# A change to a kernel

A Trainium2 kernel in Tile for eight cores. Each change is traced through the code before it is run; then its result is given, and at the end why.

## The inputs

From the reference program:

~~~python
kernel_name = 'mk_seq_preln_d1_jaxref_r8_53ecdb'
~~~

The reference program's inputs, by name, type and shape, before any split over the cores:

~~~text
L0_attn_input_states: bfloat16 [2, 512, 512]
L0_attn_in_proj_w: bfloat16 [18560, 512]
L0_attn_conv_w: bfloat16 [10240, 1, 4]
L0_attn_conv_b: bfloat16 [10240]
L0_attn_dt_bias: bfloat16 [128]
L0_attn_A_log: bfloat16 [128]
L0_attn_D: bfloat16 [128]
L0_attn_norm_w: bfloat16 [8192]
L0_attn_out_w: bfloat16 [512, 8192]
L0_ffn_w1: bfloat16 [1376, 512]
L0_ffn_w3: bfloat16 [1376, 512]
L0_ffn_w2: bfloat16 [512, 1376]
L0_ffn_lora_A1: bfloat16 [16, 512]
L0_ffn_lora_B1: bfloat16 [1376, 16]
L0_ffn_lora_A3: bfloat16 [16, 512]
L0_ffn_lora_B3: bfloat16 [1376, 16]
L0_ffn_lora_A2: bfloat16 [16, 1376]
L0_ffn_lora_B2: bfloat16 [512, 16]
~~~

## The kernel

This version passes the check below.

~~~python
import concourse.bass as bass
from concourse import mybir
from concourse.masks import make_identity
AF = mybir.ActivationFunctionType
ALU = mybir.AluOpType
BF = mybir.dt.bfloat16
F32 = mybir.dt.float32
GROUP = [list(range(8))]
ALL = ("core_a", "core_b", "hbm")
EPS = 1e-5
def input_shard_spec():
    return {
        "L0_attn_dt_bias": (ALL,),
        "L0_attn_A_log": (ALL,),
        "L0_attn_D": (ALL,),
        "L0_attn_norm_w": (ALL,),
        "L0_attn_out_w": (None, ALL),
    }
def kernel(tc, ins, outs):
    nc = tc.nc
    ins = {k: v[:] for k, v in ins.items()}
    V, S, G, PE, SY = nc.vector, nc.scalar, nc.gpsimd, nc.tensor, nc.sync
    x = ins["L0_attn_input_states"]
    w_in = ins["L0_attn_in_proj_w"]
    conv_w = ins["L0_attn_conv_w"]
    conv_b = ins["L0_attn_conv_b"]
    out = outs[0]
    pid = nc.partition_id()
    with (
        tc.sbuf_pool(name="const", bufs=1) as cp,
        tc.sbuf_pool(name="work", bufs=2) as wp,
        tc.psum_pool(name="psum", bufs=1) as pp,
    ):
        def one(name):
            return pp.tile([128, 512], F32, tag="one", bufs=4, name=name)
        def big(name):
            return pp.tile([128, 1024], F32, tag="big", bufs=2, name=name)
        S.preload_act_table_set("natural_log_exp_and_others")
        x_sb = cp.tile([128, 8, 512], BF, name="x_sb", tag="xp")
        xr = x.rearrange("b (a p) f -> p (b a) f", p=128)
        wdtT = cp.tile([128, 4, 16], BF, name="wdtT")
        wbcT = cp.tile([128, 4, 256], BF, name="wbcT")
        wxT = cp.tile([128, 4, 1024], BF, name="wxT", tag="wx")
        wgT = cp.tile([128, 4, 1024], BF, name="wgT", tag="wg")
        wdn = cp.tile([16, 512], BF, name="wdn")
        owT = cp.tile([128, 8, 512], BF, name="owT")
        cw = cp.tile([128, 10, 4], BF, name="cw")
        alog = cp.tile([128, 16], BF, name="alog")
        dtb = cp.tile([128, 16], BF, name="dtb")
        dsk = cp.tile([128, 16], BF, name="dsk")
        cbb = cp.tile([128, 10], BF, name="cbb")
        nw = cp.tile([128, 8], BF, name="nw")
        def load_x(q):
            SY.dma_start(out=x_sb[:, 2 * q:2 * q + 2, :], in_=xr[:, 2 * q:2 * q + 2, :])
        def load_wx(q):
            SY.dma_start_transpose(out=wxT[:, :, 512 * q:512 * q + 512],
                                   in_=w_in[bass.ds(8192 + pid * 1024 + 512 * q, 512), :])
        SY.dma_start(out=x_sb[:, 0, :], in_=xr[:, 0, :])
        SY.dma_start(out=x_sb[:, 1, :], in_=xr[:, 1, :])
        load_x(1)
        load_wx(0)
        load_x(2)
        load_x(3)
        load_wx(1)
        ident = cp.tile([128, 128], BF, name="ident")
        make_identity(nc, ident[:])
        ones = cp.tile([128, 128], BF, name="ones")
        V.memset(ones[:], 1.0)
        mhalf = cp.tile([128, 8], F32, name="mhalf")
        V.memset(mhalf[:], -0.5)
        epsc = cp.tile([128, 1], F32, name="epsc")
        V.memset(epsc[:], EPS)
        tri = cp.tile([128, 128], BF, name="tri")
        G.affine_select(out=tri[:], in_=ones[:], compare_op=ALU.is_ge, fill=0.0, base=0,
                        pattern=[[1, 128]], channel_multiplier=-1)
        tgt = cp.tile([128, 128], BF, name="tgt")
        G.affine_select(out=tgt[:], in_=ones[:], compare_op=ALU.is_gt, fill=0.0, base=0,
                        pattern=[[-1, 128]], channel_multiplier=1)
        G.dma_start(out=wdn[:], in_=w_in[bass.ds(18432 + pid * 16, 16), :])
        for hh in range(2):
            G.dma_start(out=cw[:, 8 + hh, :], in_=conv_w[bass.ds(8192 + 1024 * hh + pid * 128, 128), 0, :])
        G.dma_start(out=cw[:, 0:8, :],
                    in_=conv_w[bass.ds(pid * 1024, 1024), 0, :].rearrange("(j p) k -> p j k", p=128))
        G.dma_start(out=dtb[:], in_=ins["L0_attn_dt_bias"].unsqueeze(0).to_broadcast([128, 16]))
        G.dma_start(out=alog[:], in_=ins["L0_attn_A_log"].unsqueeze(0).to_broadcast([128, 16]))
        for q in range(2):
            SY.dma_start_transpose(out=wbcT[:, :, 128 * q:128 * q + 128],
                                   in_=w_in[bass.ds(16384 + 1024 * q + pid * 128, 128), :])
        SY.dma_start(out=cbb[:, 0:8], in_=conv_b[bass.ds(pid * 1024, 1024)].rearrange("(j p) -> p j", p=128))
        for hh in range(2):
            SY.dma_start(out=cbb[:, 8 + hh:9 + hh], in_=conv_b[bass.ds(8192 + 1024 * hh + pid * 128, 128)].unsqueeze(1))
        SY.dma_start(out=nw[:], in_=ins["L0_attn_norm_w"].rearrange("(j p) -> p j", p=128))
        SY.dma_start(out=dsk[:], in_=ins["L0_attn_D"].unsqueeze(0).to_broadcast([128, 16]))
        SY.dma_start_transpose(out=wgT[:], in_=w_in[bass.ds(pid * 1024, 1024), :])
        SY.dma_start_transpose(out=owT[:], in_=ins["L0_attn_out_w"])
        w1T = cp.tile([128, 4, 1376], BF, name="w1T")
        w3T = cp.tile([128, 4, 1376], BF, name="w3T")
        aT = cp.tile([128, 4, 64], BF, name="aT")
        a2T = cp.tile([128, 11, 16], BF, name="a2T")
        bnat = cp.tile([128, 11, 64], BF, name="bnat")
        b2nat = cp.tile([128, 4, 16], BF, name="b2nat")
        xown = [cp.tile([64, 512], BF, name=f"xown{b}") for b in range(2)]
        def load_ffn_a():
            SY.dma_start_transpose(out=w1T[:], in_=ins["L0_ffn_w1"])
            SY.dma_start_transpose(out=w3T[:], in_=ins["L0_ffn_w3"])
            SY.dma_start_transpose(out=aT[:, :, 0:16], in_=ins["L0_ffn_lora_A1"])
            SY.dma_start_transpose(out=aT[:, :, 32:48], in_=ins["L0_ffn_lora_A3"])
            SY.dma_start_transpose(out=a2T[:, 0:10, :], in_=ins["L0_ffn_lora_A2"][:, 0:1280])
            SY.dma_start_transpose(out=a2T[:, 10:11, :], in_=ins["L0_ffn_lora_A2"][:, 1248:1376])
            G.memset(a2T[0:32, 10, :], 0.0)
        def load_ffn_b():
            w2T = cp.tile([128, 11, 512], BF, name="w2T", tag="w2")
            SY.dma_start_transpose(out=w2T[:, 0:10, :], in_=ins["L0_ffn_w2"][:, 0:1280])
            SY.dma_start_transpose(out=w2T[:, 10:11, :], in_=ins["L0_ffn_w2"][:, 1248:1376])
            G.memset(w2T[0:32, 10, :], 0.0)
            for c0, nm in ((0, "L0_ffn_lora_B1"), (32, "L0_ffn_lora_B3")):
                SY.dma_start(out=bnat[:, 0:10, c0:c0 + 16], in_=ins[nm][0:1280, :].rearrange("(t p) r -> p t r", p=128))
                SY.dma_start(out=bnat[:, 10, c0:c0 + 16], in_=ins[nm][1248:1376, :])
            SY.dma_start(out=b2nat[:], in_=ins["L0_ffn_lora_B2"].rearrange("(t p) r -> p t r", p=128))
            for b in range(2):
                for c in range(4):
                    SY.dma_start(out=xown[b][16 * c:16 * c + 16, :], in_=x[b, bass.ds(128 * c + pid * 16, 16), :])
            return w2T
        rx = cp.tile([128, 3, 2048], BF, name="rx", tag="w2")
        zero = cp.tile([128, 512], BF, name="zero", tag="mine0")
        V.memset(zero[:], 0.0)
        rx2 = cp.tile([128, 2048], BF, name="rx2", tag="part0")
        trix = rx[:, 0, :].rearrange("p (t h) -> p t h", h=16)
        V.tensor_copy(trix, tri[:].unsqueeze(2).to_broadcast([128, 128, 16]))
        diag = cp.tile([128, 24, 128], BF, name="diag")
        V.memset(aT[:], 0.0)
        V.memset(bnat[:], 0.0)
        cwf = cp.tile([128, 40], F32, name="cwf")
        cbf = cp.tile([128, 10], F32, name="cbf")
        nwf = cp.tile([128, 8], F32, name="nwf")
        xnT = cp.tile([128, 4, 1024], BF, name="xnT", tag="xnT")
        mv = cp.tile([128, 8, 2], F32, name="mv")
        rs = cp.tile([128, 8], F32, name="rs")
        def ln1(q):
            sl = slice(2 * q, 2 * q + 2)
            sts = []
            for i in (2 * q, 2 * q + 1):
                st = wp.tile([128, 6], F32, name="st")
                V.bn_stats(out=st[:], in_=x_sb[:, i, :])
                sts.append(st)
            for i, st in zip((2 * q, 2 * q + 1), sts):
                V.bn_aggr(out=mv[:, i, :], in_=st[:])
            S.activation(rs[:, sl], mv[:, sl, 1], AF.Ln, bias=epsc[:, 0:1])
            S.activation(rs[:, sl], rs[:, sl], AF.Exp, scale=-0.5)
        def ln1b(q):
            xn = wp.tile([128, 2, 512], BF, name="xn", tag="xdt")
            for z, i in enumerate((2 * q, 2 * q + 1)):
                V.tensor_scalar(xn[:, z, :], x_sb[:, i, :], mv[:, i, 0:1], rs[:, i:i + 1], ALU.subtract, ALU.mult)
            for z, i in enumerate((2 * q, 2 * q + 1)):
                pt = pp.tile([128, 1024], BF, tag="one", bufs=4, name="ptx")
                for k in range(4):
                    PE.transpose(pt[:, 128 * k:128 * k + 128], xn[:, z, 128 * k:128 * k + 128], ident[:])
                S.copy(xnT[:, :, 128 * i:128 * i + 128], pt[:, 0:512].rearrange("p (k t) -> p k t", k=4))
        E_ = mybir.EngineType
        region = tc.manual_schedule(engines={E_.PE, E_.DVE, E_.Activation, E_.Pool})
        region.__enter__()
        pre = [cp.tile([128, 10, 516], BF, name=f"pre{b}", tag=f"pre{b}") for b in range(2)]
        for b in range(2):
            V.memset(pre[b][:, :, 0:3], 0.0)
        G.tensor_copy(cwf[:], cw[:].rearrange("p j k -> p (j k)"))
        for j in range(32, 40):
            G.tensor_scalar(diag[:, j - 16, :], ident[:], cwf[:, j:j + 1], None, ALU.mult)
        G.tensor_copy(cbf[:], cbb[:])
        G.tensor_copy(nwf[:], nw[:])
        for j in range(8):
            for k in (2, 3):
                G.tensor_scalar(diag[:, 2 * j + k - 2, :], ident[:], cwf[:, 4 * j + k:4 * j + k + 1], None, ALU.mult)
        pw = one("pwarm")
        for i in range(13):
            PE.matmul(pw[:], ones[:], zero[:], start=True, stop=True)
        ln1(0)
        ln1(1)
        ln1b(0)
        ln1b(1)
        ptd = pp.tile([128, 1024], BF, tag="one", bufs=4, name="ptd")
        for k in range(4):
            PE.transpose(ptd[:, 16 * k:16 * k + 16], wdn[:, 128 * k:128 * k + 128], ident[0:16, 0:16])
        S.copy(wdtT[:].rearrange("p k h -> p (k h)"), ptd[:, 0:64])
        def proj(b, j, act=False):
            ps = one("pproj")
            for k in range(4):
                lhsT = wxT[:, k, 128 * j:128 * j + 128] if j < 8 else wbcT[:, k, 128 * (j - 8):128 * (j - 7)]
                PE.matmul(ps[:], lhsT, xnT[:, k, 512 * b:512 * b + 512], start=(k == 0), stop=(k == 3))
            if act:
                S.copy(pre[b][:, j, 3:515], ps[:])
            else:
                V.tensor_copy(pre[b][:, j, 3:515], ps[:])
        ln1(2)
        ln1(3)
        proj(0, 0)
        proj(0, 1)
        ln1b(2)
        proj(0, 2)
        ln1b(3)
        proj(0, 3)
        pdt = one("pdt")
        proj(0, 4)
        for i in range(8):
            for k in range(4):
                PE.matmul(pdt[:, 16 * i:16 * i + 16], xnT[:, k, 128 * i:128 * i + 128], wdtT[:, k, :],
                          start=(k == 0), stop=(k == 3))
        v = cp.tile([128, 8, 16], F32, name="v")
        na = cp.tile([128, 8, 16], F32, name="na")
        dt = cp.tile([128, 8, 16], F32, name="dt")
        dtbf = cp.tile([128, 8, 16], BF, name="dtbf")
        aexp = cp.tile([128, 16], F32, name="aexp")
        dA = cp.tile([128, 8, 16], F32, name="dA")
        dAh = cp.tile([128, 8, 16], BF, name="dAh")
        dAl = cp.tile([128, 8, 16], BF, name="dAl")
        S.activation(aexp[:], alog[:], AF.Exp)
        V.tensor_tensor(v[:], pdt[:, 0:128].rearrange("p (c h) -> p c h", c=8),
                        dtb[:].unsqueeze(1).to_broadcast([128, 8, 16]), ALU.add)
        V.scalar_tensor_tensor(na[:], v[:], -1.0, v[:], ALU.mult, ALU.min)
        S.activation(na[:], na[:], AF.Exp)
        S.activation(na[:], na[:], AF.Ln, bias=1.0)
        V.scalar_tensor_tensor(dt[:], v[:], 0.0, na[:], ALU.max, ALU.add)
        V.scalar_tensor_tensor(dA[:], dt[:], -1.0, aexp[:].unsqueeze(1).to_broadcast([128, 8, 16]),
                               ALU.mult, ALU.mult)
        V.tensor_copy(dAh[:], dA[:])
        dec = cp.tile([128, 3, 128], F32, name="dec")
        ecum = dec[:, 0, :].rearrange("p (c h) -> p c h", c=8)
        wst = cp.tile([128, 8, 16], BF, name="wst")
        cdec = cp.tile([128, 8, 16], BF, name="cdec")
        def decays():
            pcu = one("pcu")
            for m, lt in enumerate((tri, tgt, ones)):
                for z, d in enumerate((dAh, dAl)):
                    PE.matmul(pcu[:, 128 * m:128 * m + 128], lt[:], d[:].rearrange("p c h -> p (c h)"),
                              start=(z == 0), stop=(z == 1))
            S.activation(dec[:].rearrange("p m f -> p (m f)"), pcu[:, 0:384], AF.Exp)
        def decays2():
            V.tensor_tensor(wst[:], dec[:, 1, :].rearrange("p (c h) -> p c h", c=8), dt[:], ALU.mult)
            V.tensor_copy(cdec[:], dec[:, 2, :].rearrange("p (c h) -> p c h", c=8))
        L = cp.tile([128, 8, 16, 128], BF, name="L")
        Rs = {}
        def mk_R(c):
            R = (rx2[:] if c % 3 == 2 else rx[:, 1 + c % 3, :]).rearrange("p (t h) -> p t h", h=16)
            eng = G if c in (4, 7) else V
            eng.tensor_tensor(R, trix, dAh[:, c, :].unsqueeze(1).to_broadcast([128, 128, 16]), ALU.mult)
            Rs[c] = R
        def diff(c, q):
            R = Rs[c]
            pd = one("pd")
            PE.matmul(pd[:], tgt[:], R[:, 32 * q:32 * q + 32, :].rearrange("p t h -> p (t h)"),
                      start=True, stop=True)
            S.activation(L[:, c, :, 32 * q:32 * q + 32].rearrange("p h t -> p t h"),
                         pd[:].rearrange("p (t h) -> p t h", h=16), AF.Exp)
        bT = cp.tile([64, 11, 128], BF, name="bT")
        b2T = cp.tile([16, 512], BF, name="b2T")
        st_ = {}
        tc_ = {}
        def conv_t(b, j, pool=False):
            if j == 0:
                tc_[b] = cp.tile([128, 8, 512], BF, name=f"ct{b}", tag=("xp", "wx")[b])
            t1 = wp.tile([128, 512], BF, name="t1", tag="xw")
            if pool:
                G.tensor_scalar(t1[:], pre[b][:, j, 1:513], cwf[:, 4 * j + 1:4 * j + 2], None, ALU.mult)
            else:
                S.activation(t1[:], pre[b][:, j, 1:513], AF.Copy, scale=cwf[:, 4 * j + 1:4 * j + 2])
            V.tensor_scalar(tc_[b][:, j, :], pre[b][:, j, 0:512], cwf[:, 4 * j:4 * j + 1], cbf[:, j:j + 1],
                            ALU.mult, ALU.add)
            V.tensor_tensor(tc_[b][:, j, :], tc_[b][:, j, :], t1[:], ALU.add)
        def conv_bc(b):
            for m, nm in ((0, "BT"), (1, "CT")):
                t = cp.tile([128, 512], BF, name=f"{nm}{b}")
                ps = one("pbc")
                for k in range(4):
                    PE.matmul(ps[:], diag[:, 16 + 4 * m + k, :], pre[b][:, 8 + m, k:k + 512],
                              start=(k == 0), stop=(k == 3))
                S.activation(t[:], ps[:], AF.Silu, bias=cbf[:, 8 + m:9 + m])
                st_[nm, b] = t
        def bc2(b):
            bn = cp.tile([128, 4, 128], BF, name=f"Bn{b}")
            gm = cp.tile([128, 4, 128], BF, name=f"gm{b}")
            BT, CT = st_["BT", b], st_["CT", b]
            pt = pp.tile([128, 1024], BF, tag="one", bufs=4, name="ptb")
            for c in range(4):
                PE.transpose(pt[:, 128 * c:128 * c + 128], BT[:, 128 * c:128 * c + 128], ident[:])
            V.tensor_copy(bn[:].rearrange("p c n -> p (c n)"), pt[:, 0:512])
            pG = one("pG")
            for c in range(4):
                tsl = slice(128 * c, 128 * c + 128)
                PE.matmul(pG[:, tsl], BT[:, tsl], CT[:, tsl], start=True, stop=True)
            V.tensor_tensor(gm[:], pG[:].rearrange("p (c t) -> p c t", c=4),
                            tri[:].unsqueeze(1).to_broadcast([128, 4, 128]), ALU.mult)
            st_["Bn", b], st_["gm", b] = bn, gm
        def conv_x(i):
            b, c = divmod(i, 4)
            xt = wp.tile([128, 64, 16], BF, name="xt", bufs=2)
            for hf in range(2):
                ps = one("pcv")
                for jj in range(4):
                    j = 4 * hf + jj
                    o = ps[:, 128 * jj:128 * jj + 128]
                    PE.matmul(o, tc_[b][:, j, 128 * c:128 * c + 128], ident[:], start=(jj == 0), stop=False,
                              skip_group_check=True)
                    for k in (2, 3):
                        PE.matmul(o, pre[b][:, j, 128 * c + k:128 * c + k + 128], diag[:, 2 * j + k - 2, :],
                                  start=False, stop=(k == 3), skip_group_check=True)
                S.activation(xt[:, :, 8 * hf:8 * hf + 8].rearrange("p q h -> p h q"),
                             ps[:].rearrange("p (h q) -> p h q", h=8), AF.Silu)
            st_["xt", i] = xt
        def gate(i, hf):
            if hf == 0:
                st_["sg", i] = wp.tile([128, 1024], BF, name="sg", bufs=3)
            sg = st_["sg", i]
            ps = one("pg")
            for k in range(4):
                PE.matmul(ps[:], xnT[:, k, 128 * i:128 * i + 128], wgT[:, k, 512 * hf:512 * hf + 512],
                          start=(k == 0), stop=(k == 3))
            S.activation(sg[:, 512 * hf:512 * hf + 512], ps[:], AF.Silu)
        def hb(ap):
            return ap.unsqueeze(1).to_broadcast([128, 64, 16])
        def h3(ap):
            return ap.rearrange("p (h q) -> p h q", h=16)
        def prep_v(i):
            b, c = divmod(i, 4)
            V.tensor_tensor(L[:, i], L[:, i], st_["gm", b][:, c, :].unsqueeze(1).to_broadcast([128, 16, 128]),
                            ALU.mult)
            xdt = wp.tile([128, 64, 16], BF, name="xdt")
            V.tensor_tensor(xdt[:], st_["xt", i][:], hb(dtbf[:, i, :]), ALU.mult)
            st_["xdt", i] = xdt
        def prep_g(i):
            xt = st_["xt", i]
            if i % 4 < 3:
                xw = wp.tile([128, 64, 16], BF, name="xw")
                (V if i == 0 else G).tensor_tensor(xw[:], xt[:], hb(wst[:, i, :]), ALU.mult)
                st_["xw", i] = xw
            xd = wp.tile([128, 16, 64], BF, name="xd")
            G.tensor_tensor(xd[:], xt[:].rearrange("p q h -> p h q"),
                            dsk[:].unsqueeze(2).to_broadcast([128, 16, 64]), ALU.mult)
            st_["xd", i] = xd
        def core_pe(i):
            b, c = divmod(i, 4)
            tsl = slice(128 * c, 128 * c + 128)
            if c > 0:
                if c < 3:
                    st_["sn", i] = wp.tile([128, 1024], BF, name="sn")
                    G.tensor_tensor(h3(st_["sn", i][:]), h3(st_["S", b][:]),
                                    cdec[:, i, :].unsqueeze(2).to_broadcast([128, 16, 64]), ALU.mult)
                pi = big("pi")
                for hf in range(2):
                    PE.matmul(pi[:, 512 * hf:512 * hf + 512], st_["CT", b][:, tsl],
                              st_["S", b][:, 512 * hf:512 * hf + 512], start=True, stop=True)
                z = wp.tile([128, 1024], BF, name="z", bufs=1)
                V.tensor_tensor(h3(z[:]), h3(pi[:]), ecum[:, i, :].unsqueeze(2).to_broadcast([128, 16, 64]), ALU.mult)
                st_["z", i] = z
            py = big("py")
            M, xdt = L[:, i], st_["xdt", i]
            for h in range(16):
                PE.matmul(py[:, 64 * h:64 * h + 64], M[:, h, :], xdt[:, :, h], start=True, stop=True)
            xd = st_["xd", i][:].rearrange("p h q -> p (h q)")
            if c > 0:
                V.tensor_tensor(st_["z", i][:], st_["z", i][:], xd, ALU.add)
                xd = st_["z", i][:]
            y = L[:, i, 0:8, :].rearrange("p h t -> p (h t)")
            V.tensor_tensor(y, py[:], xd, ALU.add)
            V.tensor_tensor(y, y, st_["sg", i][:], ALU.mult)
            st_["g", i] = y
            if c < 3:
                sn = st_["sn", i] if c > 0 else wp.tile([128, 1024], BF, name="sn")
                for hf in range(2):
                    ps = one("pst")
                    PE.matmul(ps[:], st_["Bn", b][:, c, :],
                              st_["xw", i][:, :, 8 * hf:8 * hf + 8].rearrange("p q h -> p h q"),
                              start=True, stop=True)
                    hs = slice(512 * hf, 512 * hf + 512)
                    if c > 0:
                        V.tensor_tensor(sn[:, hs], ps[:], sn[:, hs], ALU.add)
                    else:
                        S.copy(sn[:, hs], ps[:])
                st_["S", b] = sn
        def tr_g(i):
            g = st_["g", i]
            ss = wp.tile([128, 2], F32, name="ss")
            pt = pp.tile([128, 1024], BF, tag="one", bufs=4, name="ptg")
            for j in range(8):
                PE.transpose(pt[:, 128 * j:128 * j + 128], g[:, 128 * j:128 * j + 128], ident[:])
            gT = L[:, i, 8:16, :].rearrange("p h t -> p (h t)")
            S.copy(gT, pt[:])
            S.activation(st_["sg", i][:], g, AF.Square, accum_out=ss[:, 0:1])
            V.tensor_scalar(ss[:, 1:2], ss[:, 0:1], 1.0 / 1024, EPS, ALU.mult, ALU.add)
            G.tensor_tensor(ss[:, 1:2], ss[:, 1:2], mhalf[:, 0:1], ALU.pow)
            st_["gT", i], st_["ss", i] = gT, ss
        def outproj(i):
            b, c = divmod(i, 4)
            gT, ss = st_["gT", i], st_["ss", i]
            po = one("po")
            for j in range(8):
                PE.matmul(po[:], gT[:, 128 * j:128 * j + 128], owT[:, j, :], start=(j == 0), stop=(j == 7))
            if i == 4:
                part[1] = cp.tile([128, 4, 512], BF, name="part1", tag="xp")
            S.activation(part[b][:, c, :], po[:], AF.Copy, scale=ss[:, 1:2])
        part = [cp.tile([128, 4, 512], BF, name="part0", tag="part0"), None]
        recv, every = [None, None], [None, None]
        mine = [cp.tile([64, 512], BF, name=f"mine{b}", tag=f"mine{b}") for b in range(2)]
        def exchange(b):
            recv[b] = cp.tile([64, 8, 512], BF, name=f"recv{b}", tag=("pre0", "xnT")[b])
            with tc.collective(replica_groups=GROUP, shared_outs=[recv[b][:]], sems=1) as cc:
                (rsem,) = cc.sems
                inc = cc.remote_dma_broadcast_einops(recv[b][:], part[b][:], remote_sem=rsem,
                                                     rearrange="R (S a) c f -> S (c a) R f",
                                                     sizes={"S": 8})
                cc.wait_inc(rsem, inc, acquire=[recv[b][:]])
        def lora_prep():
            pt = pp.tile([128, 1024], BF, tag="one", bufs=4, name="ptl")
            for t in range(8):
                PE.transpose(pt[0:64, 128 * t:128 * t + 128], bnat[:, t, :], ident[:])
            V.tensor_copy(bT[:, 0:8, :].rearrange("p t f -> p (t f)"), pt[0:64, :])
            pt = pp.tile([128, 1024], BF, tag="one", bufs=4, name="ptl")
            for t in range(3):
                PE.transpose(pt[0:64, 128 * t:128 * t + 128], bnat[:, 8 + t, :], ident[:])
            for t in range(4):
                PE.transpose(pt[0:16, 384 + 128 * t:512 + 128 * t], b2nat[:, t, :], ident[:])
            V.tensor_copy(bT[:, 8:11, :].rearrange("p t f -> p (t f)"), pt[0:64, 0:384])
            V.tensor_scalar(b2T[:], pt[0:16, 384:896], 2.0, None, ALU.mult)
        def ffn_a1(b):
            N = 64
            r = recv[b]
            ps = one("pr")
            PE.matmul(ps[0:N, :], ident[0:N, 0:N], xown[b][:], start=True, stop=False)
            for q in range(8):
                PE.matmul(ps[0:N, :], ident[0:N, 0:N], r[:, q, :], start=False, stop=(q == 7))
            x1 = wp.tile([N, 512], F32, name="x1")
            S.copy(x1[:], ps[0:N, :])
            st = wp.tile([N, 6], F32, name="st2")
            m2 = wp.tile([N, 4], F32, name="m2")
            V.bn_stats(out=st[:], in_=ps[0:N, :])
            V.bn_aggr(out=m2[:, 0:2], in_=st[:])
            V.tensor_scalar(m2[:, 2:3], m2[:, 1:2], EPS, None, ALU.add)
            G.tensor_tensor(m2[:, 3:4], m2[:, 2:3], mhalf[0:N, 0:1], ALU.pow)
            xn = wp.tile([N, 512], BF, name="xn2", bufs=1)
            V.tensor_scalar(xn[:], ps[0:N, :], m2[:, 0:1], m2[:, 3:4], ALU.subtract, ALU.mult)
            st_["xn2", b], st_["x1", b] = xn, x1
        def ffn_a2(b):
            N = 64
            xn = st_["xn2", b]
            pt = pp.tile([128, 1024], BF, tag="one", bufs=4, name="pt2")
            for k in range(4):
                PE.transpose(pt[:, N * k:N * k + N], xn[:, 128 * k:128 * k + 128], ident[0:N, 0:N])
            xT = wp.tile([128, 4, N], BF, name="xT2")
            st_["xT", b] = xT
            V.tensor_copy(xT[:].rearrange("p k t -> p (k t)"), pt[:, 0:4 * N])
        def ffn_low(b):
            N = 64
            xT = st_["xT", b]
            pl = one("pl")
            for k in range(4):
                PE.matmul(pl[0:64, 0:N], aT[:, k, :], xT[:, k, :], start=(k == 0), stop=(k == 3))
            low = wp.tile([64, N], BF, name="low")
            V.tensor_scalar(low[:], pl[0:64, 0:N], 2.0, None, ALU.mult)
            st_["low", b] = low
            st_["gT2", b] = wp.tile([128, 11, N], BF, name="gT2")
        def ffn_h(b, g0, g1):
            N = 64
            xT, low, gT = st_["xT", b], st_["low", b], st_["gT2", b]
            n = g1 - g0
            ph = {}
            for nm, wT, r0 in (("h1", w1T, 0), ("h3", w3T, 32)):
                ph[nm] = one("p" + nm)
                for t in range(g0, g1):
                    f0 = 128 * t if t < 10 else 1248
                    o = ph[nm][:, N * (t - g0):N * (t - g0) + N]
                    for k in range(4):
                        PE.matmul(o, wT[:, k, f0:f0 + 128], xT[:, k, :], start=(k == 0 and t == g0), stop=False,
                                  skip_group_check=True)
                for t in range(g0, g1):
                    o = ph[nm][:, N * (t - g0):N * (t - g0) + N]
                    PE.matmul(o, bT[r0:r0 + 16, t, :], low[r0:r0 + 16, :], start=False, stop=True,
                              skip_group_check=True)
            sl = wp.tile([128, 8 * N], BF, name="sl", bufs=1)
            S.activation(sl[:, 0:n * N], ph["h1"][:, 0:n * N], AF.Silu)
            V.tensor_tensor(gT[:, g0:g1, :].rearrange("p t f -> p (t f)"), ph["h3"][:, 0:n * N],
                            sl[:, 0:n * N], ALU.mult)
        def ffn_w2(b, g0, g1):
            N = 64
            gT, x1 = st_["gT2", b], st_["x1", b]
            if g0 == 0:
                st_["pb", b] = big("p2")
            p2, pl2 = st_["pb", b][:, 0:512], st_["pb", b][:, 512:1024]
            for t in range(g0, g1):
                PE.matmul(pl2[0:16, 0:N], a2T[:, t, :], gT[:, t, :], start=(t == 0), stop=(t == 10))
            for t in range(g0, g1):
                PE.matmul(p2[0:N, :], gT[:, t, :], w2T[:, t, :], start=(t == 0), stop=False)
            if g1 == 11:
                low2 = wp.tile([16, N], BF, name="low2")
                V.tensor_copy(low2[:], pl2[0:16, 0:N])
                PE.matmul(p2[0:N, :], low2[:], b2T[:], start=False, stop=True)
                V.tensor_tensor(mine[b][:], p2[0:N, :], x1[:], ALU.add)
        def gather(b):
            every[b] = cp.tile([64, 8, 512], BF, name=f"every{b}", tag=("wg", "wx")[b])
            with tc.collective(replica_groups=GROUP, shared_outs=[every[b][:]], sems=1) as cc:
                (rsem,) = cc.sems
                inc = cc.remote_dma_broadcast_einops(every[b][:], mine[b][:], remote_sem=rsem,
                                                     repeat="R p f -> S p R f")
                cc.wait_inc(rsem, inc, acquire=[every[b][:]])
            for c in range(4):
                SY.dma_start(out=out[b, 128 * c:128 * c + 128, :].rearrange("(r a) f -> a r f", r=8),
                             in_=every[b][16 * c:16 * c + 16, :, :])
        mk_R(0)
        proj(0, 5, True)
        proj(0, 6, True)
        proj(0, 7)
        V.tensor_tensor(dAl[:], dA[:], dAh[:], ALU.subtract)
        mk_R(1)
        order = [(0, j) for j in (8, 9)] + [(1, j) for j in range(10)]
        ts = [(0, j) for j in range(8)]
        conv_t(*ts.pop(0), pool=True)
        conv_t(*ts.pop(0), pool=True)
        for c in range(8):
            for q in range(4):
                diff(c, q)
                if q % 2 == 1 and order:
                    b, j = order.pop(0)
                    proj(b, j, act=(c >= 3 and q == 1))
                if q == 2 and ts and c >= 1:
                    conv_t(*ts.pop(0), pool=(c not in (3, 5)))
            if c + 3 < 8:
                mk_R(c + 3)
            if c == 0:
                decays()
                mk_R(2)
                V.tensor_copy(dtbf[:], dt[:])
            if c == 1:
                decays2()
            if c >= 4:
                for j in (2 * c - 8, 2 * c - 7):
                    V.tensor_scalar(owT[:, j, :], owT[:, j, :], nwf[:, j:j + 1], None, ALU.mult)
        while ts:
            conv_t(*ts.pop(0))
        region.__exit__(None, None, None)
        load_ffn_a()
        w2T = load_ffn_b()
        conv_bc(0)
        conv_x(0)
        bc2(0)
        gate(0, 0)
        prep_g(0)
        prep_v(0)
        gate(0, 1)
        for i in range(8):
            core_pe(i)
            if i < 7:
                if i == 2:
                    conv_bc(1)
                conv_x(i + 1)
                if i == 2:
                    bc2(1)
                prep_g(i + 1)
                prep_v(i + 1)
                gate(i + 1, 0)
                if i < 2:
                    for j in range(4 * i, 4 * i + 4):
                        conv_t(1, j)
                tr_g(i)
                if i == 5:
                    ffn_a2(0)
                gate(i + 1, 1)
                outproj(i)
                if i == 3:
                    exchange(0)
                    lora_prep()
                if i == 4:
                    ffn_a1(0)
                if i == 5:
                    ffn_low(0)
            else:
                ffn_h(0, 0, 8)
                tr_g(i)
                ffn_h(0, 8, 11)
                outproj(i)
                exchange(1)
                ffn_w2(0, 0, 6)
        ffn_a1(1)
        ffn_w2(0, 6, 11)
        gather(0)
        ffn_a2(1)
        ffn_low(1)
        ffn_h(1, 0, 6)
        ffn_h(1, 6, 11)
        ffn_w2(1, 0, 6)
        ffn_w2(1, 6, 11)
        gather(1)
~~~

## The check

Each version is built for the chip and then run in the instruction-level simulator with its race detector on. The run must end, and the outputs must be finite and agree with the reference within bounds. A version can fail by a data race, a semaphore race, a deadlock, NaN or inf, wrong values, a read of memory that it has not written, or a refusal by the build. The simulator fills memory that was never written with NaN and refuses most reads of bytes that still belong to an earlier tile. Tile gives a tile its slot at its first write; tiles of one tag take their slots in the order in which the code first writes them, while other ready work may be reordered; a deadlock over slots is found when the kernel is built. The race detector takes semaphore waits and drains, with what follows from them, as order. Queue order serves between TensorE's matmuls and transposes, except in the row-tile case below; on another engine it does not order a compute instruction's write after an earlier compute instruction's read, whatever the distance. It also counts as data races, when nothing orders them, two engines on one PSUM bank and 32-partition quadrant, reads included; two matmuls from different row tiles of one tiling mode into one bank and quadrant; and two Pool instructions in which different Q7 cores both read or both write the same 16 partitions, the cores being counted from each operand's start partition. A wait on an engine's compute instruction covers its earlier compute instructions. Most reads of SBUF or PSUM bytes last written under another tensor's name are refused, padding included.

## Change 1, to the kernel above

~~~diff
--- before.py
+++ after.py
@@ -99,7 +99,9 @@
         a2T = cp.tile([128, 11, 16], BF, name="a2T")
         bnat = cp.tile([128, 11, 64], BF, name="bnat")
         b2nat = cp.tile([128, 4, 16], BF, name="b2nat")
-        xown = [cp.tile([64, 512], BF, name=f"xown{b}") for b in range(2)]
+        SEG = [[0, 1, 2, 3], [4, 5, 6], [7]]
+        xown = [cp.tile([16 * len(sg), 512], BF, name=f"xown{z}") for z, sg in enumerate(SEG)]
+        sel = cp.tile([128, 4, 64], BF, name="sel")
         def load_ffn_a():
             SY.dma_start_transpose(out=w1T[:], in_=ins["L0_ffn_w1"])
             SY.dma_start_transpose(out=w3T[:], in_=ins["L0_ffn_w3"])
@@ -117,19 +119,25 @@
                 SY.dma_start(out=bnat[:, 0:10, c0:c0 + 16], in_=ins[nm][0:1280, :].rearrange("(t p) r -> p t r", p=128))
                 SY.dma_start(out=bnat[:, 10, c0:c0 + 16], in_=ins[nm][1248:1376, :])
             SY.dma_start(out=b2nat[:], in_=ins["L0_ffn_lora_B2"].rearrange("(t p) r -> p t r", p=128))
-            for b in range(2):
-                for c in range(4):
-                    SY.dma_start(out=xown[b][16 * c:16 * c + 16, :], in_=x[b, bass.ds(128 * c + pid * 16, 16), :])
+            for z, sg in enumerate(SEG):
+                for e, i in enumerate(sg):
+                    b, c = divmod(i, 4)
+                    SY.dma_start(out=xown[z][16 * e:16 * e + 16, :], in_=x[b, bass.ds(128 * c + pid * 16, 16), :])
             return w2T
         rx = cp.tile([128, 3, 2048], BF, name="rx", tag="w2")
         zero = cp.tile([128, 512], BF, name="zero", tag="mine0")
         V.memset(zero[:], 0.0)
         rx2 = cp.tile([128, 2048], BF, name="rx2", tag="part0")
         trix = rx[:, 0, :].rearrange("p (t h) -> p t h", h=16)
-        V.tensor_copy(trix, tri[:].unsqueeze(2).to_broadcast([128, 128, 16]))
         diag = cp.tile([128, 24, 128], BF, name="diag")
         V.memset(aT[:], 0.0)
         V.memset(bnat[:], 0.0)
+        G.memset(sel[:], 0.0)
+        for c in range(4):
+            G.tensor_copy(sel[:, c, 16 * c:16 * c + 16], ident[:, 0:16])
+            for r in range(1, 8):
+                G.tensor_tensor(sel[:, c, 16 * c:16 * c + 16], sel[:, c, 16 * c:16 * c + 16],
+                                ident[:, 16 * r:16 * r + 16], ALU.add)
         cwf = cp.tile([128, 40], F32, name="cwf")
         cbf = cp.tile([128, 10], F32, name="cbf")
         nwf = cp.tile([128, 8], F32, name="nwf")
@@ -194,12 +202,13 @@
         ln1(3)
         proj(0, 0)
         proj(0, 1)
+        proj(0, 2)
+        proj(0, 3)
         ln1b(2)
-        proj(0, 2)
         ln1b(3)
-        proj(0, 3)
         pdt = one("pdt")
-        proj(0, 4)
+        proj(0, 4, True)
+        V.tensor_copy(trix, tri[:].unsqueeze(2).to_broadcast([128, 128, 16]))
         for i in range(8):
             for k in range(4):
                 PE.matmul(pdt[:, 16 * i:16 * i + 16], xnT[:, k, 128 * i:128 * i + 128], wdtT[:, k, :],
@@ -397,16 +406,19 @@
                 part[1] = cp.tile([128, 4, 512], BF, name="part1", tag="xp")
             S.activation(part[b][:, c, :], po[:], AF.Copy, scale=ss[:, 1:2])
         part = [cp.tile([128, 4, 512], BF, name="part0", tag="part0"), None]
-        recv, every = [None, None], [None, None]
-        mine = [cp.tile([64, 512], BF, name=f"mine{b}", tag=f"mine{b}") for b in range(2)]
-        def exchange(b):
-            recv[b] = cp.tile([64, 8, 512], BF, name=f"recv{b}", tag=("pre0", "xnT")[b])
-            with tc.collective(replica_groups=GROUP, shared_outs=[recv[b][:]], sems=1) as cc:
+        recv, every = {}, {}
+        mine = [cp.tile([16 * len(sg), 512], BF, name=f"mine{z}", tag=f"mine{z}") for z, sg in enumerate(SEG)]
+        def exchange(z):
+            b, n = SEG[z][0] // 4, len(SEG[z])
+            c0 = SEG[z][0] % 4
+            if z == 0:
+                st_["recv"] = cp.tile([128, 8, 512], BF, name="recv", tag="pre0")
+            recv[z] = st_["recv"][:, SEG[z][0]:SEG[z][0] + n, :]
+            with tc.collective(replica_groups=GROUP, shared_outs=[recv[z]], sems=1) as cc:
                 (rsem,) = cc.sems
-                inc = cc.remote_dma_broadcast_einops(recv[b][:], part[b][:], remote_sem=rsem,
-                                                     rearrange="R (S a) c f -> S (c a) R f",
-                                                     sizes={"S": 8})
-                cc.wait_inc(rsem, inc, acquire=[recv[b][:]])
+                inc = cc.remote_dma_broadcast_einops(recv[z], part[b][:, c0:c0 + n, :], remote_sem=rsem,
+                                                     rearrange="R (S a) c f -> S (R a) c f", sizes={"S": 8})
+                cc.wait_inc(rsem, inc, acquire=[recv[z]])
         def lora_prep():
             pt = pp.tile([128, 1024], BF, tag="one", bufs=4, name="ptl")
             for t in range(8):
@@ -419,46 +431,45 @@
                 PE.transpose(pt[0:16, 384 + 128 * t:512 + 128 * t], b2nat[:, t, :], ident[:])
             V.tensor_copy(bT[:, 8:11, :].rearrange("p t f -> p (t f)"), pt[0:64, 0:384])
             V.tensor_scalar(b2T[:], pt[0:16, 384:896], 2.0, None, ALU.mult)
-        def ffn_a1(b):
-            N = 64
-            r = recv[b]
+        def ffn_a1(z):
+            n = len(SEG[z])
+            N = 16 * n
             ps = one("pr")
-            PE.matmul(ps[0:N, :], ident[0:N, 0:N], xown[b][:], start=True, stop=False)
-            for q in range(8):
-                PE.matmul(ps[0:N, :], ident[0:N, 0:N], r[:, q, :], start=False, stop=(q == 7))
+            PE.matmul(ps[0:N, :], ident[0:N, 0:N], xown[z][:], start=True, stop=False)
+            for c in range(n):
+                PE.matmul(ps[0:N, :], sel[:, c, 0:N], recv[z][:, c, :], start=False, stop=(c == n - 1))
             x1 = wp.tile([N, 512], F32, name="x1")
-            S.copy(x1[:], ps[0:N, :])
             st = wp.tile([N, 6], F32, name="st2")
             m2 = wp.tile([N, 4], F32, name="m2")
             V.bn_stats(out=st[:], in_=ps[0:N, :])
             V.bn_aggr(out=m2[:, 0:2], in_=st[:])
-            V.tensor_scalar(m2[:, 2:3], m2[:, 1:2], EPS, None, ALU.add)
-            G.tensor_tensor(m2[:, 3:4], m2[:, 2:3], mhalf[0:N, 0:1], ALU.pow)
+            G.tensor_scalar(m2[:, 3:4], m2[:, 1:2], EPS, -0.5, ALU.add, ALU.pow)
+            S.copy(x1[:], ps[0:N, :])
             xn = wp.tile([N, 512], BF, name="xn2", bufs=1)
             V.tensor_scalar(xn[:], ps[0:N, :], m2[:, 0:1], m2[:, 3:4], ALU.subtract, ALU.mult)
-            st_["xn2", b], st_["x1", b] = xn, x1
-        def ffn_a2(b):
-            N = 64
-            xn = st_["xn2", b]
+            st_["xn2", z], st_["x1", z] = xn, x1
+        def ffn_a2(z):
+            N = 16 * len(SEG[z])
+            xn = st_["xn2", z]
             pt = pp.tile([128, 1024], BF, tag="one", bufs=4, name="pt2")
             for k in range(4):
                 PE.transpose(pt[:, N * k:N * k + N], xn[:, 128 * k:128 * k + 128], ident[0:N, 0:N])
             xT = wp.tile([128, 4, N], BF, name="xT2")
-            st_["xT", b] = xT
+            st_["xT", z] = xT
             V.tensor_copy(xT[:].rearrange("p k t -> p (k t)"), pt[:, 0:4 * N])
-        def ffn_low(b):
-            N = 64
-            xT = st_["xT", b]
+        def ffn_low(z):
+            N = 16 * len(SEG[z])
+            xT = st_["xT", z]
             pl = one("pl")
             for k in range(4):
                 PE.matmul(pl[0:64, 0:N], aT[:, k, :], xT[:, k, :], start=(k == 0), stop=(k == 3))
             low = wp.tile([64, N], BF, name="low")
             V.tensor_scalar(low[:], pl[0:64, 0:N], 2.0, None, ALU.mult)
-            st_["low", b] = low
-            st_["gT2", b] = wp.tile([128, 11, N], BF, name="gT2")
-        def ffn_h(b, g0, g1):
-            N = 64
-            xT, low, gT = st_["xT", b], st_["low", b], st_["gT2", b]
+            st_["low", z] = low
+            st_["gT2", z] = wp.tile([128, 11, N], BF, name="gT2")
+        def ffn_h(z, g0, g1):
+            N = 16 * len(SEG[z])
+            xT, low, gT = st_["xT", z], st_["low", z], st_["gT2", z]
             n = g1 - g0
             ph = {}
             for nm, wT, r0 in (("h1", w1T, 0), ("h3", w3T, 32)):
@@ -477,31 +488,44 @@
             S.activation(sl[:, 0:n * N], ph["h1"][:, 0:n * N], AF.Silu)
             V.tensor_tensor(gT[:, g0:g1, :].rearrange("p t f -> p (t f)"), ph["h3"][:, 0:n * N],
                             sl[:, 0:n * N], ALU.mult)
-        def ffn_w2(b, g0, g1):
-            N = 64
-            gT, x1 = st_["gT2", b], st_["x1", b]
+        def ffn_w2(z, g0, g1):
+            N = 16 * len(SEG[z])
+            gT = st_["gT2", z]
             if g0 == 0:
-                st_["pb", b] = big("p2")
-            p2, pl2 = st_["pb", b][:, 0:512], st_["pb", b][:, 512:1024]
+                st_["pb", z] = one("p2")
+            pb = st_["pb", z]
+            pl2 = pb[0:16, 4 * N:5 * N]
             for t in range(g0, g1):
-                PE.matmul(pl2[0:16, 0:N], a2T[:, t, :], gT[:, t, :], start=(t == 0), stop=(t == 10))
-            for t in range(g0, g1):
-                PE.matmul(p2[0:N, :], gT[:, t, :], w2T[:, t, :], start=(t == 0), stop=False)
-            if g1 == 11:
-                low2 = wp.tile([16, N], BF, name="low2")
-                V.tensor_copy(low2[:], pl2[0:16, 0:N])
-                PE.matmul(p2[0:N, :], low2[:], b2T[:], start=False, stop=True)
-                V.tensor_tensor(mine[b][:], p2[0:N, :], x1[:], ALU.add)
-        def gather(b):
-            every[b] = cp.tile([64, 8, 512], BF, name=f"every{b}", tag=("wg", "wx")[b])
-            with tc.collective(replica_groups=GROUP, shared_outs=[every[b][:]], sems=1) as cc:
+                for k in range(4):
+                    PE.matmul(pb[:, N * k:N * k + N], w2T[:, t, 128 * k:128 * k + 128], gT[:, t, :],
+                              start=(t == 0 and k == 0), stop=False, skip_group_check=True)
+                PE.matmul(pl2, a2T[:, t, :], gT[:, t, :], start=False, stop=(t == 10), skip_group_check=True)
+        def ffn_out(z):
+            N = 16 * len(SEG[z])
+            pb, x1 = st_["pb", z], st_["x1", z]
+            low2 = wp.tile([16, N], BF, name="low2")
+            V.tensor_copy(low2[:], pb[0:16, 4 * N:5 * N])
+            for k in range(4):
+                PE.matmul(pb[:, N * k:N * k + N], b2T[:, 128 * k:128 * k + 128], low2[:], start=False, stop=True,
+                          skip_group_check=True)
+            yT = wp.tile([128, 4 * N], BF, name="yT", tag="sl", bufs=1)
+            V.tensor_copy(yT[:], pb[:, 0:4 * N])
+            pt = pp.tile([128, 1024], BF, tag="one", bufs=4, name="pto")
+            for k in range(4):
+                PE.transpose(pt[0:N, 128 * k:128 * k + 128], yT[:, N * k:N * k + N], ident[:])
+            V.tensor_tensor(mine[z][:], pt[0:N, 0:512], x1[:], ALU.add)
+        def gather(z):
+            N = 16 * len(SEG[z])
+            every[z] = cp.tile([N, 8, 512], BF, name=f"every{z}", tag=("wg", "wx", "xnT")[z])
+            with tc.collective(replica_groups=GROUP, shared_outs=[every[z][:]], sems=1) as cc:
                 (rsem,) = cc.sems
-                inc = cc.remote_dma_broadcast_einops(every[b][:], mine[b][:], remote_sem=rsem,
+                inc = cc.remote_dma_broadcast_einops(every[z][:], mine[z][:], remote_sem=rsem,
                                                      repeat="R p f -> S p R f")
-                cc.wait_inc(rsem, inc, acquire=[every[b][:]])
-            for c in range(4):
+                cc.wait_inc(rsem, inc, acquire=[every[z][:]])
+            for e, i in enumerate(SEG[z]):
+                b, c = divmod(i, 4)
                 SY.dma_start(out=out[b, 128 * c:128 * c + 128, :].rearrange("(r a) f -> a r f", r=8),
-                             in_=every[b][16 * c:16 * c + 16, :, :])
+                             in_=every[z][16 * e:16 * e + 16, :, :])
         mk_R(0)
         proj(0, 5, True)
         proj(0, 6, True)
@@ -569,20 +593,34 @@
                     ffn_a1(0)
                 if i == 5:
                     ffn_low(0)
+                if i == 6:
+                    exchange(1)
             else:
+                tail = tc.manual_schedule(engines={E_.PE})
+                tail.__enter__()
                 ffn_h(0, 0, 8)
                 tr_g(i)
                 ffn_h(0, 8, 11)
+                ffn_a1(1)
                 outproj(i)
-                exchange(1)
-                ffn_w2(0, 0, 6)
-        ffn_a1(1)
-        ffn_w2(0, 6, 11)
-        gather(0)
+                exchange(2)
+        ffn_w2(0, 0, 11)
         ffn_a2(1)
         ffn_low(1)
+        ffn_out(0)
+        gather(0)
         ffn_h(1, 0, 6)
         ffn_h(1, 6, 11)
-        ffn_w2(1, 0, 6)
-        ffn_w2(1, 6, 11)
+        ffn_a1(2)
+        ffn_w2(1, 0, 11)
+        ffn_out(1)
         gather(1)
+        ffn_a2(2)
+        ffn_low(2)
+        ffn_h(2, 0, 6)
+        ffn_h(2, 6, 11)
+        ffn_w2(2, 0, 6)
+        ffn_w2(2, 6, 11)
+        ffn_out(2)
+        gather(2)
+        tail.__exit__(None, None, None)
~~~

### Trace

1. Hunks in order.
 - SEG, three `xown` tiles (64, 48 and 16 rows), new `sel` [128,4,64].
 - `xown` loads follow SEG; the `trix` copy leaves this place; Pool builds `sel`.
 - `proj(0,2)` and `proj(0,3)` move ahead of `ln1b(2)`; `proj(0,4)` is evacuated by ScalarE; the `trix` copy lands inside the region.
 - `exchange(z)`: one `recv` [128,8,512] in tag `pre0`, three slices, new einops layout; `mine` becomes three tiles.
 - `ffn_a1` to `ffn_h`: N = 64, 48, 16; the rank sum goes through `sel`; rsqrt becomes one Pool instruction.
 - `ffn_w2`: transposed output in one `one` bank; new `ffn_out` with `yT` in tag `sl`; `gather` uses tags `wg`, `wx`, `xnT`.
 - Tail: a PE manual region, `exchange(1)` after i=6, `exchange(2)` after i=7.

2. `sel`. Is any byte read before it is written? `G.memset(sel[:], 0.0)` fills all 128 rows. For c=0, `ident[:, 0:16]` is copied into columns 0–15, then r=1..7 add `ident[:,16r:16r+16]`. Row p gets 1 at column p mod 16. c=1 fills 16–31, c=3 fills 48–63. The sums are 0 or 1, exact in bf16. Every operand starts at partition 0, so each Q7 core keeps its own 16 partitions; the read-after-write chain gets Tile's waits.

3. Exchange layout. With `"R (S a) c f -> S (R a) c f"` and S=8, a is 16. Sender R puts rows 16S..16S+15 into receiver S at partitions 16R..16R+15. z=0: `part[0][:,0:4]` into `recv[:,0:4]`; z=1: `part[1][:,0:3]` into `recv[:,4:7]`; z=2: `part[1][:,3:4]` into `recv[:,7:8]`. Shapes match, and all eight ranks together fill 128 partitions of each slice.

4. Rank sum. Output row 16c+a of `sel[:, c, 0:N]` against `recv[z][:, c, :]` is the sum over R of partition 16R+a, column c. z=1, c=2: columns 32–47 of 48 are the ones, the others zero. z=2: c=0, N=16. `xown[z]` row 16e+a holds `x[b,128c+16pid+a]`, the same row. The first matmul has `start=True` over N rows and later ones cover the same N rows, so the bits are set and they add. K=48 or 16 and then K=128 are not two row tiles of one mode. Values agree.

5. `recv` lifetime. Could a remote write hit live `pre0`? The slot holds 10320 bytes against 8192 for `recv`. `pre[0]` is last read by `conv_x(3)`, issued at i=2; `exchange(0)` comes after `outproj(3)`. The tile is first written there, so its slot waits for `pre0`'s release. Slices 1 and 2 are disjoint from the one `ffn_a1(0)` reads. How the collective signals readiness for a slice is not printed; the declared `shared_outs` and `acquire` name exactly the slice read.

6. `part[1]`. `exchange(1)` sends columns 0..2 while `outproj(7)` writes column 3: disjoint bytes.

7. Moved work. `proj(0,2)` and `proj(0,3)` read `xnT[:, k, 0:512]`, produced by `ln1b(0)` and `ln1b(1)`, both earlier on PE and ScalarE. `pdt` reads columns up to 1023 and comes after `ln1b(3)`. `trix` is written before `mk_R(0)`, its first reader. V's order is projection copies, `ln1b`, `trix`, then `v`; nothing in it depends on a later V instruction. `one` slots turn over, since `ptx` is evacuated by ScalarE ahead of the `proj(0,4)` copy. No cycle.

8. rsqrt: `G.tensor_scalar(m2[:, 3:4], m2[:, 1:2], EPS, -0.5, ALU.add, ALU.pow)`. Operands are SBUF, written by `bn_aggr`; the two scalars are immediates. Pool already executes `pow` in `tr_g`, though as `tensor_tensor`. The Trainium skill does not say whether Pool's scalar form takes `pow`; a small build risk remains.

9. `ffn_w2` bank. N=64: columns 0–255 for k=0..3 and 256–319 for `pl2`, within 512. Only t=0, k=0 has `start=True`, and its M is 128. The Trainium skill's PSUM page states that this clears bits over the whole 2 KiB bank on the written quadrants, so k=1..3 and `pl2` overwrite first and add later. t=10 reads zeroed rows 0–31 of `a2T` and `w2T`, so nothing is counted twice. That page's warning about a second `first_mm` does not bite: no later start exists in the bank, including `ffn_w2(2,6,11)`.

10. `ffn_out`. `low2` reads `pb[0:16,256:320]`, written under that name; `b2T` [16,128] slices against `low2` [16,N] have `start=False` and add to columns 0..4N. All K=16 operands start at partition 0, so there is one row tile. V's reads of the bank and PE's writes share it, and Tile serializes same-bank engine pairs. `yT` is [128,4N]; transposes give [N,128] at 128k in a 2 KiB bf16 bank. `mine` adds one PSUM input and SBUF `x1`. Only a bf16 rounding of the FFN branch is new.

11. Slots in the tail. `sl`/`yT` has one buffer: sl(0,0–8), sl(0,8–11), yT(0), sl(1,0–6), and so on. sl(1) waits for yT(0)'s transposes, which PE issues before `ffn_h(1,0,6)`. `xn2` has one buffer: xn(1) is read in `ffn_a2(1)`, ahead of `ffn_a1(2)`. `x1` has two: x1(2) needs x1(0), whose reader is in `ffn_out(0)`, earlier. gT2(2) needs gT2(0), last read in `ffn_w2(0)`. `one`: pb(0) is held across pt2(1) and pl(1), within four banks; pb(1) likewise comes after pr(2).

12. Does PE stall across cores? `ffn_a1(1)` sits ahead of `outproj(7)` and waits for `exchange(1)`, which needs only `outproj(4..6)` everywhere, all before the tail. `ffn_a1(2)` waits for `exchange(2)`, which needs `outproj(7)`, earlier on PE. No cycle.

13. `every` tags. `wg` is last read by `gate(7)`, `wx` (ct1) by `conv_x(7)`, `xnT` by `gate(7)`; each precedes its gather. Every tile is 8192 bytes per partition, as its slot. Output reads take rows 16e..16e+15 of what the gather filled.

14. Space. Growth is `xown` 1024, `sel` 512, `mine2` 1024: 2560 bytes. Const tiles add up to about 169856 bytes: 61728 through `b2nat`; `xown` and `sel` 3584; `rx`, `mine` and `part0` 19456; `diag` and small floats 6400; `xnT`, `mv` and `rs` 8288; `pre` 20672; decay tiles 4928; L 32768; `bT`/`b2T` 3840; B, C and gm tiles 8192. Work tiles come to about 39424. The total, 209280, is below about 212,800 bytes by about 3500 bytes.

15. Weighing. No read precedes its writer, no slot cycle appears, and the PSUM bits hold. The riskiest new access is the shared `recv` tile filled by three collectives; `cc.wait_inc(rsem, inc, acquire=[recv[z]])` closes it for each slice. Residual risk lies in unprinted builder rules: Pool `pow` with an immediate, and the partition-side einops. The forecast is a pass.

Verdict before the run: it passes the check (chance of passing: 75 in 100).

### Result

The version was refused by the build.

~~~text
AssertionError: tensor_scalar on nc.gpsimd: op0=add and op1=pow must each be one of bypass, add, subtract, mult, max, min, is_equal, is_gt, is_ge, is_le, is_lt, the Pool engine's TENSOR_SCALAR op set (neuron-cc: NCC_IXCG966 "Instruction engine check failed (Pool)"; a bit-vector op pair is a Vector-engine-only form there, NCC_IBIR766). not_equal and the bit-vector ops run on nc.vector.tensor_scalar; divide, pow, mod and abs_max on neither engine's tensor_scalar
~~~

## Trying a fix

The message names a `tensor_scalar` on `nc.gpsimd` with op0=add and op1=pow. In `ffn_a1` that is `G.tensor_scalar(m2[:, 3:4], m2[:, 1:2], EPS, -0.5, ALU.add, ALU.pow)`. Step 8 left this form open as a build risk and then let it pass. Pool's set for the scalar form holds add but not pow, and the message also rules pow out on `nc.vector.tensor_scalar`. The change set the fault off by folding the epsilon addition and the power into one instruction. The repair needs a legal add followed by the tensor form of pow against `mhalf`, which `tr_g` already uses. Both can stay on Pool, so no Vector step returns between `bn_aggr` and the power. No other printed scalar form uses pow.

~~~diff
--- before.py
+++ after.py
@@ -444,5 +444,6 @@
             V.bn_stats(out=st[:], in_=ps[0:N, :])
             V.bn_aggr(out=m2[:, 0:2], in_=st[:])
-            G.tensor_scalar(m2[:, 3:4], m2[:, 1:2], EPS, -0.5, ALU.add, ALU.pow)
+            G.tensor_scalar(m2[:, 2:3], m2[:, 1:2], EPS, None, ALU.add)
+            G.tensor_tensor(m2[:, 3:4], m2[:, 2:3], mhalf[0:N, 0:1], ALU.pow)
             S.copy(x1[:], ps[0:N, :])
             xn = wp.tile([N, 512], BF, name="xn2", bufs=1)
~~~

Add is in the printed Pool set, and the tensor form of pow stood at this place before the change. Column 2 of `m2` is already allocated, so space does not grow. Both instructions start at partition 0, so each Q7 core reads what it wrote, and Tile supplies the wait. The build had stopped early, so the three `recv` slices, the tail's PE order or the space total of about 209280 bytes may still hide a fault. A pass is more likely than not. Chance of passing: 72 in 100.

The patched version passed the check.

The run confirms that Pool's scalar add followed by the tensor form of `pow` builds, and that the rest of change 1 passes the check with it; the patched version was not run on a chip. The patch cures the fault for the check and adds no order beyond what the value needs. It gives up the single-instruction form of the inverse root but keeps both steps on Pool. No further place needs mending.

## Why change 1 failed

The deciding rule is the build's, and the message is its source: a scalar instruction is checked op by op against the set of its own form and engine, so one illegal op refuses a pair whose other op is legal. Before the change these lines were protected by a split: VectorE added `EPS` into `m2[:, 2:3]`, and `G.tensor_tensor` raised that column to the exponent in `mhalf`.

On a chip. The build refuses this version, so no program exists and nothing reaches a chip.

The trace in hindsight. Step 8 stood at the faulty line and passed over it. It noted that Pool executes `pow` in `tr_g` "though as `tensor_tensor`", called the rest "a small build risk" and went on; step 15 repeated that risk and forecast a pass. A form shown for one instruction was given too much weight for another. The printed code gave a hint: `tr_g` and the old `ffn_a1` both form the sum in `V.tensor_scalar` and send only the power to `G.tensor_tensor`, and every other `G.tensor_scalar` in the failing version uses `ALU.mult` alone. That pattern suggests a limit on the scalar form; it does not prove one, and only the message gives the op set.

The patched version passed the check, so the run met no fault in what the trace concluded about slots, space, PSUM bits and the exchanges.

To carry over. When a change fuses two instructions into one `tensor_scalar`, check each ALU op against the set for that instruction on that engine: `pow` accepted by Pool's `tensor_tensor` is refused by `tensor_scalar` on Pool and on VectorE.
